# A change to a kernel

A Trainium2 kernel in Tile for eight cores. Each change is traced through the code before it is run; then its result is given, and at the end why.

## The inputs

From the reference program:

~~~python
kernel_name = 'mk_conv_attn_hybrid_d2_conv_nchw384_bd3b13'
~~~

The reference program's inputs, by name, type and shape, before any split over the cores:

~~~text
x: bfloat16 [8, 384, 32, 32]
L0_conv_norm_w: bfloat16 [384]
L0_conv_in_proj_w: bfloat16 [768, 384]
L0_conv_conv1d_w: bfloat16 [384, 4]
L0_conv_conv1d_b: bfloat16 [384]
L0_conv_x_proj_w: bfloat16 [56, 384]
L0_conv_dt_proj_w: bfloat16 [384, 24]
L0_conv_dt_proj_b: bfloat16 [384]
L0_conv_A_log: bfloat16 [384, 16]
L0_conv_D_param: bfloat16 [384]
L0_conv_out_proj_w: bfloat16 [384, 384]
L0_conv_scale_mod: bfloat16 [1]
L0_conv_dw_w: bfloat16 [384, 3, 3]
L0_conv_dw_b: bfloat16 [384]
L0_conv_res_scale: bfloat16 [1]
L1_attn_Wq: bfloat16 [384, 384]
L1_attn_bq: bfloat16 [384]
L1_attn_Wk: bfloat16 [384, 384]
L1_attn_bk: bfloat16 [384]
L1_attn_Wv: bfloat16 [384, 384]
L1_attn_bv: bfloat16 [384]
L1_attn_Wo: bfloat16 [384, 384]
L1_attn_bo: bfloat16 [384]
L1_ffn_c_fc_1: bfloat16 [1536, 32]
L1_ffn_c_fc_2: bfloat16 [1, 12]
L1_ffn_c_proj_1: bfloat16 [32, 1536]
L1_ffn_c_proj_2: bfloat16 [12, 1]
~~~

## The kernel

This version passes the check below.

~~~python
from contextlib import ExitStack
import concourse.bass as bass
from concourse import mybir
ACT = mybir.ActivationFunctionType
ALU = mybir.AluOpType
AX = mybir.AxisListType
ET = mybir.EngineType
BF = mybir.dt.bfloat16
F32 = mybir.dt.float32
PSUM = bass.MemoryType.PSUM
C, T, N, R, H = 384, 1024, 16, 24, 6
J = 3
CHUNKS = [(0, 512), (512, 256), (768, 256)]
POSTS = {"P": [(0, 256), (256, 256), (512, 256), (896, 128)], "Q": [(768, 128)]}
P0 = "L0_conv_"
EXPLN = "natural_log_exp_and_others"
def input_shard_spec():
    return {"x": (("core_a", "core_b", "hbm"), None, None, None)}
def rev(ap):
    return ap[:, ::-1]
def pipe(items, stages, deep, mark=None):
    n, k = len(items), len(stages)
    held = [None] * n
    if deep:
        for step in range(n + k - 1):
            for s in range(k - 1, -1, -1):
                i = step - s
                if 0 <= i < n:
                    held[i] = stages[s](items[i], held[i])
            yield mark
        return
    for i in range(n):
        held[i] = stages[0](items[i], None)
        if k > 2 and i:
            stages[2](items[i - 1], held[i - 1])
        yield mark
        held[i] = stages[1](items[i], held[i])
        yield
    if k > 2:
        stages[2](items[-1], held[-1])
        yield
class Plan:
    def __init__(self):
        self.clk = {k: 0.0 for k in "VAGP"}
        self.rd = {}
        self.acc = {}
        self.slot = {}
        self.fill = None
        self.m = 0.0
    def reset(self):
        self.__init__()
    def alloc(self, tile, ring, bufs):
        name = tile[:].tensor.name
        ring.append(name)
        self.slot[name] = self.acc.get(ring[-1 - bufs], 0.0) if len(ring) > bufs else 0.0
        return tile
    def cost(self, key, nm, out, ins, n):
        if key == "P":
            return n * 0.53
        if key == "A":
            return n * 0.86 + 70
        if key == "G":
            return n * 2.03 + 60
        if nm == "tensor_tensor_scan":
            return n * 2.13 + 40
        slow = any(a.space == PSUM or a.dtype == F32 for a in [out] + ins)
        return n * (1.05 if slow else 0.56) + 60
    def keep_busy(self, start, a):
        t = max(self.rd.get(v.tensor.name, 0.0) for v in a[1:3])
        if start:
            t = max(t, self.slot.get(a[0].tensor.name, 0.0))
        while t - self.clk["P"] > 150:
            self.fill()
            self.clk["P"] += 80
    def note(self, key, nm, a, k):
        aps = [v for v in list(a) + list(k.values()) if hasattr(v, "tensor") and hasattr(v, "free_size")]
        if not aps or nm == "dma_start":
            self.clk[key] += 60
            return
        out = k["out"] if "out" in k else aps[0]
        ins = [v for v in aps if v is not out]
        n = max(v.free_size() for v in aps) if nm == "reduce_max" else out.free_size()
        t = self.clk[key]
        for v in ins:
            t = max(t, self.rd.get(v.tensor.name, 0.0))
        if key == "P" and k.get("start"):
            t = max(t, self.slot.pop(out.tensor.name, 0.0))
        f = t + self.cost(key, nm, out, ins, n)
        self.clk[key] = f
        self.rd[out.tensor.name] = f + (180 if key == "P" else 120)
        for v in aps:
            self.acc[v.tensor.name] = f + 100
        self.m = max(self.m, f + 150)
class Eng:
    def __init__(self, e, key, plan):
        self.e, self.key, self.plan = e, key, plan
    def __getattr__(self, nm):
        f = getattr(self.e, nm)
        def g(*a, **k):
            if self.key == "P" and self.plan.fill is not None:
                self.plan.keep_busy(k.get("start"), a)
            r = f(*a, **k)
            self.plan.note(self.key, nm, a, k)
            return r
        return g
def kernel(tc, ins, outs):
    nc = tc.nc
    plan = Plan()
    V, A, G, PE = (Eng(e, k, plan) for e, k in ((nc.vector, "V"), (nc.scalar, "A"), (nc.gpsimd, "G"), (nc.tensor, "P")))
    SP = nc.sync
    out = outs[0]
    X = {k: v[tuple(slice(None) for _ in v.shape)] for k, v in ins.items()}
    es, es_bw, es_pro, es_main = ExitStack(), ExitStack(), ExitStack(), ExitStack()
    pool = lambda st, name, bufs=1, **k: st.enter_context(tc.tile_pool(name=name, bufs=bufs, **k))
    con = pool(es, "con")
    dram = pool(es, "dram", 1, space=bass.MemoryType.DRAM)
    bw = pool(es_bw, "bw", 1, side="right")
    dAp = pool(es_bw, "dAp", 3, side="right")
    hp = pool(es_bw, "hp", 3, side="right")
    cbp = pool(es_bw, "cbp", 4, side="right")
    pro = pool(es_pro, "pro")
    where = {k: pro for k in ("win", "c1w", "xpw", "dtw", "c1d", "upad", "winT", "xpT", "dtT")}
    where.update({k: bw for k in ("wo_m", "pj1", "fc1", "dww", "dwd", "xpad", "uf", "ub", "dl1", "duT1",
                                  "Dd", "f2", "p2")})
    def T_(shape, dt, name):
        return where.get(name, con).tile(shape, dt, name=name)
    x_sb = T_([128, J, T], BF, "x_sb")
    xin = X["x"][0].rearrange("c h w -> c (h w)").rearrange("(j p) t -> p j t", p=128)
    for j in range(J):
        [SP, A, G][j].dma_start(out=x_sb[:, j, :], in_=xin[:, j, :])
    win = T_([128, 6, C], BF, "win")
    wr = X[P0 + "in_proj_w"].rearrange("(m p) c -> p m c", p=128)
    SP.dma_start(out=win[:, :3, :], in_=wr[:, :3, :])
    A.dma_start(out=win[:, 3:, :], in_=wr[:, 3:, :])
    def col(name, key, w=1, eng=SP):
        t = T_([128, J, w], BF, name)
        src = X[key]
        if len(src.shape) == 1:
            a = src.rearrange("(j p o) -> p j o", p=128, o=1)
        elif len(src.shape) == 2:
            a = src.rearrange("(j p) k -> p j k", p=128)
        else:
            a = src.rearrange("(j p) a b -> p j (a b)", p=128)
        eng.dma_start(out=t[:], in_=a)
        return t
    normw = col("normw", P0 + "norm_w", 1, A)
    c1w = col("c1w", P0 + "conv1d_w", 4, SP)
    c1b = col("c1b", P0 + "conv1d_b", 1, G)
    xpw = T_([56, C], BF, "xpw")
    A.dma_start(out=xpw[:], in_=X[P0 + "x_proj_w"])
    dtw = col("dtw", P0 + "dt_proj_w", R, G)
    dtb = col("dtb", P0 + "dt_proj_b", 1, G)
    alog = col("alog", P0 + "A_log", N)
    Dp = col("Dp", P0 + "D_param")
    dww = col("dww", P0 + "dw_w", 9)
    dwb = col("dwb", P0 + "dw_b")
    wo_m = col("wo_m", P0 + "out_proj_w", C)
    bq = col("bq", "L1_attn_bq")
    bk = col("bk", "L1_attn_bk")
    bv = col("bv", "L1_attn_bv")
    bo = col("bo", "L1_attn_bo")
    Wq = col("Wq", "L1_attn_Wq", C)
    Wk = col("Wk", "L1_attn_Wk", C)
    Wv = col("Wv", "L1_attn_Wv", C)
    Wo = col("Wo", "L1_attn_Wo", C)
    fc1 = T_([128, 12, 32], BF, "fc1")
    SP.dma_start(out=fc1[:], in_=X["L1_ffn_c_fc_1"].rearrange("(m p) i -> p m i", p=128))
    pj1 = T_([32, 1536], BF, "pj1")
    SP.dma_start(out=pj1[:], in_=X["L1_ffn_c_proj_1"])
    sc2 = T_([128, 2], BF, "sc2")
    SP.dma_start(out=sc2[:, 0:1], in_=X[P0 + "scale_mod"].rearrange("(a b) -> a b", a=1).broadcast_to([128, 1]))
    SP.dma_start(out=sc2[:, 1:2], in_=X[P0 + "res_scale"].rearrange("(a b) -> a b", a=1).broadcast_to([128, 1]))
    f2 = T_([128, 12], BF, "f2")
    SP.dma_start(out=f2[:], in_=X["L1_ffn_c_fc_2"].broadcast_to([128, 12]))
    p2 = T_([128, 12], BF, "p2")
    SP.dma_start(out=p2[:], in_=X["L1_ffn_c_proj_2"].rearrange("a b -> b a").broadcast_to([128, 12]))
    ident = T_([128, 128], BF, "ident")
    G.memset(ident[:], 1.0)
    G.affine_select(out=ident[:], in_=ident[:], pattern=[[-1, 128]], base=0, channel_multiplier=1,
                    compare_op=ALU.is_equal, fill=0.0)
    ones = T_([128, 128], BF, "ones")
    V.memset(ones[:], 1.0)
    eps6 = T_([128, 1], F32, "eps6")
    V.memset(eps6[:], 1e-6)
    eps5 = T_([128, 1], F32, "eps5")
    V.memset(eps5[:], 1e-5)
    def f32col(src, name, w=1):
        t = T_([128, J, w], F32, name)
        V.tensor_copy(t[:], src[:])
        return t
    dtb_f, c1b_f, dwb_f, bo_f, bk_f = (f32col(a, n) for a, n in (
        (dtb, "dtb_f"), (c1b, "c1b_f"), (dwb, "dwb_f"), (bo, "bo_f"), (bk, "bk_f")))
    bq_f = T_([128, J, 1], F32, "bq_f")
    V.tensor_scalar(bq_f[:], bq[:], 0.125, None, ALU.mult)
    negA = T_([128, J, N], F32, "negA")
    def diag(name, src, w, eng=V):
        t = T_([128, J, w, 128], BF, name)
        for j in range(J):
            for k in range(w):
                eng.tensor_scalar(t[:, j, k, :], ident[:], src[:, j, k:k + 1], None, ALU.mult)
        return t
    c1d = diag("c1d", c1w, 4)
    upad = T_([128, J, T + 6], BF, "upad")
    xpad = T_([128, J, 34, 34], BF, "xpad")
    G.memset(xpad[:], 0.0)
    G.memset(upad[:, :, 0:3], 0.0)
    G.memset(upad[:, :, T + 3:T + 6], 0.0)
    sz = T_([128, J, T], BF, "sz")
    uf = T_([128, J, T], BF, "uf")
    ub = T_([128, J, T], BF, "ub")
    dl = [T_([128, J, T], F32, "dl%d" % d) for d in range(2)]
    duT = [T_([128, 8, C], BF, "duT%d" % d) for d in range(2)]
    Bt = [T_([128, 8, N], F32, "Bt%d" % d) for d in range(2)]
    cdram = [dram.tile([N, T], BF, name="cdram%d" % d) for d in range(2)]
    winT = T_([128, J, 2 * C], BF, "winT")
    xpT = T_([128, J, 56], BF, "xpT")
    dtT = T_([R, C], BF, "dtT")
    ybs = T_([128, J, T], BF, "ybs")
    woT = T_([128, J, C], BF, "woT")
    RT = T_([128, 2, C], BF, "RT")
    Rm = T_([128, J, 128], BF, "Rm")
    fcT = T_([128, 1536], BF, "fcT")
    pjT = T_([128, 12, 128], BF, "pjT")
    bo2 = T_([128, J, 1], F32, "bo2")
    mts = T_([128, 128], BF, "mts")
    mst = T_([128, 128], BF, "mst")
    rsd = T_([128, 128], BF, "rsd")
    cs = T_([128, 1], F32, "cs")
    H2 = [slice(0, 512), slice(512, 1024)]
    x32 = lambda ap: ap.rearrange("p (a b) -> p a b", b=32)
    xn = lambda j, hf: xpad[:, j, 1 + hf * 16:17 + hf * 16, 1:33]
    with tc.tile_pool(name="ps0", bufs=6, space=PSUM) as ps0:
        def pm(dt=F32, w=512):
            return ps0.tile([128, w], dt, name="pm", tag="pm")
        sq = pro.tile([128, J, T], BF, name="sq")
        lnv = pro.tile([128, T], F32, name="lnv")
        rstd = pro.tile([128, T], F32, name="rstd")
        for j in range(J):
            V.tensor_tensor(sq[:, j, :], x_sb[:, j, :], x_sb[:, j, :], ALU.mult)
        A.preload_act_table_set(EXPLN)
        for s in H2:
            ss = pm()
            for j in range(J):
                PE.matmul(ss[:], ones[:], sq[:, j, s], start=(j == 0), stop=(j == J - 1))
            A.activation(lnv[:, s], ss[:], ACT.Ln, bias=eps6[:], scale=1.0 / C)
            A.activation(rstd[:, s], lnv[:, s], ACT.Exp, scale=-0.5)
        A.activation(negA[:], alog[:], ACT.Exp)
        V.tensor_scalar(negA[:], negA[:], -1.0, None, ALU.mult)
        for m in range(6):
            tp = pm(BF, 1024)
            for j in range(J):
                PE.transpose(tp[:, j * 128:(j + 1) * 128], win[:, m, j * 128:(j + 1) * 128], ident[:])
            (V.tensor_copy if m % 2 else A.copy)(
                winT[:, :, m * 128:(m + 1) * 128], tp[:, :C].rearrange("p (j e) -> p j e", j=J))
        tp = pm(BF, 1024)
        for j in range(J):
            PE.transpose(tp[:, j * 128:j * 128 + 56], xpw[:, j * 128:(j + 1) * 128], ident[:56, :56])
        V.tensor_copy(xpT[:], tp[:, :C].rearrange("p (j e) -> p j e", j=J)[:, :, :56])
        tp = pm(BF, 1024)
        for j in range(J):
            PE.transpose(tp[:R, j * 128:(j + 1) * 128], dtw[:, j, :], ident[:])
        V.tensor_copy(dtT[:], tp[:R, :C])
        for j in range(J):
            for hf in range(2):
                V.scalar_tensor_tensor(xn(j, hf), x32(x_sb[:, j, H2[hf]]), normw[:, j, :], x32(rstd[:, H2[hf]]),
                                       ALU.mult, ALU.mult)
        for m in range(J):
            for hf in range(2):
                ps = pm()
                for j in range(J):
                    PE.matmul(x32(ps[:]), winT[:, j, m * 128:(m + 1) * 128], xn(j, hf),
                              start=(j == 0), stop=(j == J - 1))
                V.tensor_copy(upad[:, m, 3 + hf * 512:3 + hf * 512 + 512], ps[:])
        def conv(d, u):
            for m in range(J):
                for hf in range(2):
                    ps = pm()
                    for k in range(4):
                        o = hf * 512 + (k if d == 0 else 6 - k)
                        PE.matmul(ps[:], c1d[:, m, k, :], upad[:, m, o:o + 512], start=(k == 0), stop=(k == 3))
                    A.activation(u[:, m, H2[hf]], ps[:], ACT.Silu, bias=c1b_f[:, m, :])
        def xproj(d, u):
            dtr = pro.tile([R, T], BF, name="dtr", bufs=2)
            crow = pro.tile([N, T], BF, name="crow", bufs=2)
            for s in H2:
                ps = pm()
                for j in range(J):
                    PE.matmul(ps[:R, :], xpT[:, j, :R], u[:, j, s], start=(j == 0), stop=(j == J - 1))
                V.tensor_copy(dtr[:, s], ps[:R, :])
            ps = pm()
            for c in range(8):
                for j in range(J):
                    PE.matmul(ps[:, c * N:(c + 1) * N], u[:, j, c * 128:(c + 1) * 128], xpT[:, j, R:R + N],
                              start=(j == 0), stop=(j == J - 1))
            V.tensor_copy(Bt[d][:].rearrange("p c n -> p (c n)"), ps[:, :8 * N])
            for s in H2:
                ps = pm()
                for j in range(J):
                    PE.matmul(ps[:N, :], xpT[:, j, R + N:], u[:, j, s], start=(j == 0), stop=(j == J - 1))
                V.tensor_copy(crow[:, s], ps[:N, :])
            SP.dma_start(out=cdram[d][:, :], in_=crow[:])
            for j in range(J):
                for s in H2:
                    ps = pm()
                    PE.matmul(ps[:], dtT[:, j * 128:(j + 1) * 128], dtr[:, s], start=True, stop=True)
                    A.activation(dl[d][:, j, s], ps[:], ACT.Softplus, bias=dtb_f[:, j, :])
        def mkdu(d, u, cp):
            for j in range(J):
                du = pro.tile([128, T], BF, name="du", bufs=2)
                V.tensor_tensor(du[:], dl[d][:, j, :], u[:, j, :], ALU.mult)
                tp = pm(BF, 1024)
                for c in range(8):
                    PE.transpose(tp[:, c * 128:(c + 1) * 128], du[:, c * 128:(c + 1) * 128], ident[:])
                cp(duT[d][:, :, j * 128:(j + 1) * 128], tp[:].rearrange("p (c e) -> p c e", c=8))
        conv(1, ub)
        conv(0, uf)
        for m in range(J):
            for hf in range(2):
                ps = pm()
                for j in range(J):
                    PE.matmul(x32(ps[:]), winT[:, j, C + m * 128:C + (m + 1) * 128], xn(j, hf),
                              start=(j == 0), stop=(j == J - 1))
                A.activation(sz[:, m, H2[hf]], ps[:], ACT.Silu)
        xproj(1, ub)
        xproj(0, uf)
        mkdu(1, ub, V.tensor_copy)
        mkdu(0, uf, A.copy)
    es_pro.close()
    dgc = pool(es, "dgc", 1)
    main = pool(es_main, "main", 1, reuse_waits="tile")
    dg1 = main.tile([128, 8, N, 128], BF, name="dg1")
    def mkdiag(eng, dst, bt):
        if eng is G:
            G.affine_select(out=dst, in_=bt[:, :, None].broadcast_to([128, N, 128]),
                            pattern=[[0, N], [-1, 128]], base=0, channel_multiplier=1,
                            compare_op=ALU.is_equal, fill=0.0)
        else:
            for n in range(N):
                V.tensor_scalar(dst[:, n, :], ident[:], bt[:, n:n + 1], None, ALU.mult)
    for c in range(8):
        mkdiag((G, V)[c % 2], dg1[:, c], Bt[1][:, c, :])
    Dd = diag("Dd", Dp, 1, G)
    G.tensor_scalar(rsd[:], ident[:], sc2[:, 1:2], 0.5, ALU.mult, ALU.mult)
    G.tensor_tensor(cs[:], sc2[:, 0:1], sc2[:, 1:2], ALU.mult)
    for m_, sg_ in ((mts, 1), (mst, -1)):
        G.memset(m_[:], 0.0)
        G.affine_select(out=m_[:], in_=m_[:], pattern=[[-sg_, 128]], base=0, channel_multiplier=sg_,
                        compare_op=ALU.is_ge, fill=-1e30)
    dwd = diag("dwd", dww, 9, V)
    for k, src in enumerate((f2, p2)):
        V.tensor_copy(RT[:, k, :].rearrange("p (a b) -> p a b", b=12), src[:, None, :].broadcast_to([128, 32, 12]))
        G.affine_select(out=RT[:, k, :], in_=RT[:, k, :], pattern=[[1, C]], base=0, channel_multiplier=-12,
                        compare_op=ALU.is_ge, fill=0.0)
        G.affine_select(out=RT[:, k, :], in_=RT[:, k, :], pattern=[[-1, C]], base=11, channel_multiplier=12,
                        compare_op=ALU.is_ge, fill=0.0)
    G.memset(fcT[:], 0.0)
    G.memset(pjT[:], 0.0)
    G.memset(Rm[:], 0.0)
    class Tile_:
        pass
    def mk(d, j, n, t0, L, h, init, k):
        t = Tile_()
        t.d, t.j, t.n, t.t0, t.L, t.h, t.init, t.k = d, j, n, t0, L, h, init, k
        return t
    def feed(t, px, dgs):
        t.cb = cbp.tile([128, t.L], BF, name="cb", tag="cb")
        SP.dma_start(out=t.cb[:], in_=cdram[t.d][t.n:t.n + 1, t.t0:t.t0 + t.L].broadcast_to([128, t.L]))
        t.dA = dAp.tile([128, t.L], F32, name="dA", tag="dA")
        A.activation(t.dA[:], dl[t.d][:, t.j, t.t0:t.t0 + t.L], ACT.Exp, scale=negA[:, t.j, t.n:t.n + 1])
        t.xp = px.tile([128, t.L], F32, name="xp", tag="xp")
        for c in range(t.L // 128):
            PE.matmul(t.xp[:, c * 128:(c + 1) * 128],
                      duT[t.d][:, t.t0 // 128 + c, t.j * 128:(t.j + 1) * 128], dgs(c)[:, t.n, :],
                      start=True, stop=True)
    def scan(t):
        if t.h is None:
            t.h = hp.tile([128, t.L], BF, name="h", tag="h")[:]
        if t.d == 1:
            V.tensor_tensor_scan(rev(t.h), rev(t.dA[:]), rev(t.xp[:]), 0.0, ALU.mult, ALU.add)
        else:
            V.tensor_tensor_scan(t.h, t.dA[:], t.xp[:], t.init, ALU.mult, ALU.add)
    def ymul(t, eng):
        t.pr = hp.tile([128, t.L], BF, name="pr", tag="pr")
        eng.tensor_tensor(t.pr[:], t.h, t.cb[:], ALU.mult)
    def yred(t, py, start, stop):
        for o in range(0, t.L, 512):
            w = min(512, t.L - o)
            PE.matmul(py[:, o:o + w], ident[:], t.pr[:, o:o + w], start=start, stop=stop)
    def run(tiles, px, dgs, before, after, pull, look=1, lag=2, dve_every=8):
        n = len(tiles)
        for i in range(min(look, n)):
            feed(tiles[i], px, dgs)
        for i in range(n + lag):
            if i + look < n:
                feed(tiles[i + look], px, dgs)
            if i < n:
                scan(tiles[i])
            if 1 <= i <= n:
                t = tiles[i - 1]
                ymul(t, V if t.k % dve_every == dve_every - 1 else G)
            if i >= lag:
                t = tiles[i - lag]
                if t.n == 0:
                    before(t.j)
                yred(t, t_py[0], start=t.first, stop=t.d == 0 and t.n == N - 1)
                if t.n == N - 1:
                    after(t.j)
            pull(i)
    t_py = [None]
    with tc.tile_pool(name="px", bufs=2, space=PSUM) as px, tc.tile_pool(name="py", bufs=1, space=PSUM) as pyp, \
            tc.tile_pool(name="pm1", bufs=2, space=PSUM) as pm1, tc.manual_schedule(
                engines={ET.PE, ET.DVE, ET.Activation, ET.Pool}):
        def pm(dt=F32, w=512):
            return pm1.tile([128, w], dt, name="pm", tag="pm")
        A.preload_act_table_set(EXPLN)
        def bg_bwd():
            for j in range(J):
                tp = pm(BF, 1024)
                for o in range(J):
                    PE.transpose(tp[:, o * 128:(o + 1) * 128], wo_m[:, o, j * 128:(j + 1) * 128], ident[:])
                A.activation(woT[:, j, :], tp[:, :C], ACT.Copy, scale=cs[:])
                yield
            tp = pm(BF, 1024)
            for j in range(J):
                PE.transpose(tp[:, j * 32:(j + 1) * 32], RT[:32, 0, j * 128:(j + 1) * 128], ident[:32, :32])
            yield
            A.copy(Rm[:, :, :32], tp[:, :96].rearrange("p (j i) -> p j i", j=J))
            for q in range(2):
                tp = pm(BF, 1024)
                for m in range(6):
                    PE.transpose(tp[:32, m * 128:(m + 1) * 128], fc1[:, q * 6 + m, :], ident[:])
                yield
                A.copy(fcT[:32, q * 768:(q + 1) * 768], tp[:32, :768])
            tp = pm(BF, 1024)
            for m in range(12):
                PE.transpose(tp[:, m * 32:(m + 1) * 32], pj1[:, m * 128:(m + 1) * 128], ident[:32, :32])
            yield
            A.copy(pjT[:, :, :32], tp[:, :384].rearrange("p (m i) -> p m i", m=12))
            pb = pm()
            for m in range(J):
                for j in range(J):
                    PE.matmul(pb[:, m:m + 1], Wo[:, j, m * 128:(m + 1) * 128], bv[:, j, :],
                              start=(j == 0), stop=(j == J - 1))
            yield
            V.tensor_tensor(bo2[:].rearrange("p j o -> p (j o)"), pb[:, :J],
                            bo_f[:].rearrange("p j o -> p (j o)"), ALU.add)
            th = bw.tile([128, J, T], BF, name="th")
            hb = bw.tile([128, J, 1], F32, name="hb")
            V.tensor_scalar(hb[:], dwb_f[:], 0.5, None, ALU.mult)
            for j in range(J):
                for hf in range(2):
                    ps = pm()
                    for kk in range(9):
                        dy, dx = kk // 3, kk % 3
                        PE.matmul(x32(ps[:]), dwd[:, j, kk, :],
                                  xpad[:, j, hf * 16 + dy:hf * 16 + dy + 16, dx:dx + 32],
                                  start=(kk == 0), stop=(kk == 8))
                        if kk == 4:
                            yield
                    yield
                    A.activation(th[:, j, H2[hf]], ps[:], ACT.Identity, bias=hb[:, j, :], scale=0.5)
            yield
            A.activation(th[:], th[:], ACT.Tanh)
            A.preload_act_table_set(EXPLN)
            yield
            yield
            for j in range(J):
                for hf in range(2):
                    s = H2[hf]
                    V.scalar_tensor_tensor(x32(th[:, j, s]), x32(th[:, j, s]), 1.0, xn(j, hf), ALU.add, ALU.mult)
                    yield
                    ps = pm()
                    PE.matmul(ps[:], rsd[:], th[:, j, s], start=True, stop=False)
                    PE.matmul(ps[:], ident[:], x_sb[:, j, s], start=False, stop=True)
                    yield
                    A.copy(x_sb[:, j, s], ps[:])
        bg = bg_bwd()
        dg0 = [dgc.tile([128, N, 128], BF, name="dg0_%d" % c) for c in range(4)]
        def pull(i):
            next(bg, None)
            if i in (12, 20, 28, 36):
                c = i // 8 - 1
                mkdiag(G, dg0[c][:], Bt[0][:, c, :])
        def before(j):
            t_py[0] = pyp.tile([128, T], F32, name="py", tag="py")
        def after(j):
            py = t_py[0]
            for s in H2:
                PE.matmul(py[:, s], Dd[:, j, 0, :], ub[:, j, s], start=False, stop=False)
                PE.matmul(py[:, s], Dd[:, j, 0, :], uf[:, j, s], start=False, stop=True)
            A.copy(ybs[:, j, :], py[:])
        tiles = [mk(1, j, n, 0, T, None, 0.0, j * N + n) for j in range(J) for n in range(N)]
        for t in tiles:
            t.first = t.n == 0
        run(tiles, px, lambda c: dg1[:, c], before, after, pull)
        for _ in bg:
            pass
    es_main.close()
    es_bw.close()
    es_sc = ExitStack()
    wk = pool(es, "wk", 1, reuse_waits="tile")
    banks = {}
    for k, n_ in (("a", 1), ("s", 1), ("x", 1), ("r", 1)):
        banks[k] = [(pool(es, "pm_" + k, 1, space=PSUM, reuse_waits="tile"), "pm_" + k, 1)]
    px = pool(es_sc, "px2", 3, space=PSUM, reuse_waits="tile")
    pyp = pool(es_sc, "py2", 1, space=PSUM, reuse_waits="tile")
    rings, turn = {}, {}
    def pm(k="s", dt=F32, w=512):
        turn[k] = turn.get(k, -1) + 1
        p, tag, n_ = banks[k][turn[k] % len(banks[k])]
        return plan.alloc(p.tile([128, w], dt, name=tag, tag=tag), rings.setdefault(tag, []), n_)
    def deep(k):
        return len(banks[k]) > 1
    def W_(shape, dt, name, bufs=1):
        return wk.tile(shape, dt, name=name, tag=name, bufs=bufs)
    hst = W_([128, J, N], BF, "hst")
    vx = W_([128, 8, H, 65], BF, "vx")
    qz = W_([97, H, T], BF, "qz")
    ctx = W_([128, J, T], BF, "ctx")
    gt = ybs
    kz = W_([97, H, T], BF, "kz")
    mb_ = [W_([128, 8], BF, "mb%d" % i) for i in range(2)]
    class Stream:
        def __init__(s, name, gen):
            s.name, s.gen, s.fin, s.blocked, s.last = name, gen, 0.0, False, None
        def pull(s):
            plan.m = 0.0
            r = next(s.gen, "end")
            s.fin = max(s.fin, plan.m)
            s.last = "sync" if r == "sync" else None
            return r
    streams = []
    PRIO = {"R": -3000, "X": -1500, "S": 0, "P": 2000, "Q": 2000}
    SLACK = {None: 1500, "sync": 200}
    def unblock(t):
        for o in streams:
            if o.blocked:
                o.blocked, o.fin = False, max(o.fin, t)
    def step():
        c = [s for s in streams if not s.blocked and (not gm[0] or s.name == "P")]
        if not fin[0]:
            v = plan.clk["V"]
            if plan.clk["A"] - 2500 > v or plan.clk["P"] - 1500 > v:
                return False
            c = [s for s in c if s.fin - SLACK[s.last] <= v]
        if not c:
            return False
        s = min(c, key=lambda s: s.fin + PRIO[s.name])
        r = s.pull()
        if r == "wait":
            s.blocked = True
            return True
        if r == "end":
            streams.remove(s)
        unblock(s.fin)
        return True
    fin, gm, now, pend = [False], [False], [0], []
    def evac(dst, src, scale=None, bias=None):
        n_ = dst.free_size()
        if plan.clk["V"] + n_ * 1.05 + (60 if fin[0] else 3000) < plan.clk["A"] + n_ * 0.86 + 70:
            if bias is None and scale is None:
                V.tensor_copy(dst, src)
            elif bias is None:
                V.tensor_scalar(dst, src, scale, None, ALU.mult)
            elif scale is None:
                V.tensor_scalar(dst, src, bias, None, ALU.add)
            else:
                V.tensor_scalar(dst, src, scale, bias, ALU.mult, ALU.add)
            return
        if bias is None:
            A.activation(dst, src, ACT.Copy, scale=1.0 if scale is None else scale)
        else:
            A.activation(dst, src, ACT.Identity, bias=bias, scale=1.0 if scale is None else scale)
    def evac_r(dst, src, L, m, ts, bias=None):
        ps, plain = src
        if not plain:
            evac(dst, ps[:, :L], None, bias)
        elif bias is None:
            V.tensor_tensor(dst, ps[:, :L], x_sb[:, m, ts], ALU.add)
        else:
            V.scalar_tensor_tensor(dst, ps[:, :L], bias, x_sb[:, m, ts], ALU.add, ALU.add)
    def layernorm(src, L, res, kb, q):
        xc = W_([128, J, L], BF, "xc" + q)
        xh = W_([128, J, L], BF, "xh" + q)
        nm = W_([128, L], BF, "nm" + q)
        rs = W_([128, L], BF, "rs" + q)
        lv = W_([128, L], F32, "lv" + q)
        ps = pm(kb)
        for j in range(J):
            PE.matmul(ps[:, :L], ones[:], src[:, j, :], start=(j == 0), stop=(j == J - 1))
        yield
        A.activation(nm[:], ps[:, :L], ACT.Copy, scale=-1.0 / C)
        yield "sync"
        V.tensor_tensor(xc[:], src, nm[:, None, :].broadcast_to([128, J, L]), ALU.add)
        V.tensor_tensor(xh[:], xc[:], xc[:], ALU.mult)
        yield
        yield
        ps = pm(kb)
        for j in range(J):
            PE.matmul(ps[:, :L], ones[:], xh[:, j, :], start=(j == 0), stop=(j == J - 1))
        yield
        A.activation(lv[:], ps[:, :L], ACT.Ln, bias=eps5[:], scale=1.0 / C)
        A.activation(rs[:], lv[:], ACT.Exp, scale=-0.5)
        yield "sync"
        V.tensor_tensor(xh[:], xc[:], rs[:, None, :].broadcast_to([128, J, L]), ALU.mult)
        res.append(xh)
        yield
        yield
    def pre(t0, L):
        ts = slice(t0, t0 + L)
        def mm(m, _):
            ps = pm("r")
            for j in range(J):
                PE.matmul(ps[:, :L], woT[:, j, m * 128:(m + 1) * 128], gt[:, j, ts], start=(j == 0),
                          stop=fin[0] and j == J - 1)
            if not fin[0]:
                PE.matmul(ps[:, :L], ident[:], x_sb[:, m, ts], start=False, stop=True)
            return ps, fin[0]
        yield from pipe(range(J), [mm, lambda m, ps: evac_r(x_sb[:, m, ts], ps, L, m, ts)], deep("r"))
        r = []
        yield from layernorm(x_sb[:, :, ts], L, r, "r", "r")
        xh = r[0]
        def proj(it, _):
            kind, m = it
            ps = pm("r")
            if kind == "v":
                for j in range(J):
                    PE.matmul(ps[:, :C], xh[:, j, m * 128:(m + 1) * 128], Wv[:, j, :],
                              start=(j == 0), stop=(j == J - 1))
            else:
                w = Wk if kind == "k" else Wq
                for j in range(J):
                    PE.matmul(ps[:, :L], w[:, j, m * 128:(m + 1) * 128], xh[:, j, :],
                              start=(j == 0), stop=(j == J - 1))
            return ps
        def pevac(it, ps):
            kind, m = it
            if kind == "v":
                evac(vx[:, t0 // 128 + m, :, :64], ps[:, :C].rearrange("p (h e) -> p h e", h=H))
                return
            for hh in range(2):
                p = slice(hh * 64, hh * 64 + 64)
                if kind == "k":
                    evac(kz[:64, 2 * m + hh, ts], ps[p, :L], None, bk_f[p, m, :])
                else:
                    evac(qz[:64, 2 * m + hh, ts], ps[p, :L], 0.125, bq_f[p, m, :])
        yield from pipe([("k", 0), ("q", 0), ("k", 1), ("q", 1), ("k", 2), ("q", 2)]
                        + [("v", c) for c in range(L // 128)], [proj, pevac], deep("r"))
    def maxi(b):
        S = 128 * b + 128
        np_ = (S + 511) // 512
        mx = W_([128, H, 2], F32, "mx", 2)
        mb = mb_[b % 2]
        q_ = slice(b * 128, b * 128 + 128)
        items = [(h, pc, pc * 512, min(S, pc * 512 + 512), pc == np_ - 1) for h in range(H) for pc in range(np_)]
        def sc(it, _):
            h, pc, s0, s1, lastp = it
            ps = pm("x")
            if lastp:
                PE.matmul(ps[:, s1 - s0 - 128:s1 - s0], ident[:], mts[:], start=True, stop=False,
                          skip_group_check=True)
            PE.matmul(ps[:, :s1 - s0], qz[:96, h, q_], kz[:96, h, s0:s1],
                      start=not lastp, stop=True, skip_group_check=True)
            return ps
        def rmax(it, ps):
            h, pc, s0, s1, lastp = it
            V.reduce_max(mx[:, h, pc:pc + 1], ps[:, :s1 - s0], axis=AX.X)
            if lastp and h == H - 1:
                if np_ == 2:
                    V.tensor_tensor(mx[:, :, 0], mx[:, :, 0], mx[:, :, 1], ALU.max)
                V.tensor_scalar(mb[:, :H], mx[:, :, 0], -1.0, None, ALU.mult)
        yield from pipe(items, [sc, rmax], deep("x"), "sync")
        yield
        tp = pm("x", BF, 1024)
        for h in range(H):
            PE.transpose(tp[:1, h * 128:(h + 1) * 128], mb[:, h:h + 1], ident[:])
        yield
        evac(qz[96:97, :, q_], tp[:1, :C * 2].rearrange("p (h t) -> p h t", h=H))
        yield
    def attn(b):
        nsb = b + 1
        q_ = slice(b * 128, b * 128 + 128)
        items = [(h, s0, min(s0 + 4, nsb)) for h in range(H) for s0 in range(0, nsb, 4)]
        hold = []
        def st(it, _):
            h, s0, s1 = it
            ps = pm()
            for sb in range(s0, s1):
                d_ = ps[:, (sb - s0) * 128:(sb - s0 + 1) * 128]
                dgl = sb == nsb - 1
                if dgl:
                    PE.matmul(d_, ident[:], mst[:], start=True, stop=False, skip_group_check=True)
                PE.matmul(d_, kz[:, h, sb * 128:(sb + 1) * 128], qz[:, h, q_],
                          start=not dgl, stop=True, skip_group_check=True)
            return ps
        def ex(it, ps):
            h, s0, s1 = it
            w = (s1 - s0) * 128
            pt = W_([128, 512], BF, "pt", 3)
            A.activation(pt[:, :w], ps[:, :w], ACT.Exp)
            return pt
        def pv(it, pt):
            h, s0, s1 = it
            if not hold:
                hold.append(pm("a"))
            for sb in range(s0, s1):
                PE.matmul(hold[0][:, h * 65:h * 65 + 65], pt[:, (sb - s0) * 128:(sb - s0 + 1) * 128], vx[:, sb, h, :],
                          start=(h == 0 and sb == 0), stop=(h == H - 1 and sb == nsb - 1), skip_group_check=True)
        yield from pipe(items, [st, ex, pv], deep("s"))
        yield "sync"
        rl = W_([128, H], F32, "rl", 2)
        cn = W_([128, H, 64], BF, "cn", 2)
        a = hold[0][:, :H * 65].rearrange("p (h e) -> p h e", h=H)
        V.reciprocal(rl[:], a[:, :, 64])
        V.tensor_tensor(cn[:], a[:, :, :64], rl[:, :, None].broadcast_to([128, H, 64]), ALU.mult)
        yield
        yield
        tp = pm("s", BF, 1024)
        src = cn[:].rearrange("p h e -> p (h e)")
        for j in range(J):
            PE.transpose(tp[:, j * 128:(j + 1) * 128], src[:, j * 128:(j + 1) * 128], ident[:])
        yield
        evac(ctx[:, :, q_], tp[:, :C].rearrange("p (j t) -> p j t", j=J))
        yield
    def post(t0, L, kp, q):
        ts = slice(t0, t0 + L)
        def wo(m, _):
            ps = pm(kp)
            for j in range(J):
                PE.matmul(ps[:, :L], Wo[:, j, m * 128:(m + 1) * 128], ctx[:, j, ts], start=(j == 0),
                          stop=fin[0] and j == J - 1)
            if not fin[0]:
                PE.matmul(ps[:, :L], ident[:], x_sb[:, m, ts], start=False, stop=True)
            return ps, fin[0]
        yield from pipe(range(J), [wo, lambda m, ps: evac_r(x_sb[:, m, ts], ps, L, m, ts, bo2[:, m, :])],
                        deep(kp))
        r = []
        yield from layernorm(x_sb[:, :, ts], L, r, kp, q)
        xh = r[0]
        ps = pm(kp)
        for j in range(J):
            PE.matmul(ps[:, :L], Rm[:, j, :], xh[:, j, :], start=(j == 0), stop=(j == J - 1))
        yield
        xr = W_([128, L], BF, "xr" + q)
        evac(xr[:], ps[:, :L])
        yield
        g = W_([128, 12, L], BF, "g" + q)
        gp = 512 // L
        def up(m):
            ps = pm(kp)
            for a in range(gp):
                PE.matmul(ps[:, a * L:(a + 1) * L], fcT[:, (gp * m + a) * 128:(gp * m + a + 1) * 128], xr[:],
                          start=True, stop=True)
            return ps
        n_ = 12 // gp
        gm[0] = True
        nb = 2 if deep(kp) else 1
        first = [up(m) for m in range(nb)]
        for m in range(n_):
            A.activation(g[:, gp * m:gp * m + gp, :].rearrange("p a t -> p (a t)"), first[m][:, :gp * L], ACT.Gelu)
            if not fin[0]:
                yield
            if m + nb < n_:
                first.append(up(m + nb))
        gm[0] = False
        A.preload_act_table_set(EXPLN)
        yield
        yield
        yield
        ps = pm(kp)
        for m in range(12):
            PE.matmul(ps[:, :L], pjT[:, m, :], g[:, m, :], start=(m == 0), stop=(m == 11))
        yield
        pr = W_([128, L], BF, "prj" + q)
        evac(pr[:], ps[:, :L])
        yield
        ob = W_([128, J, L], BF, "ob" + q)
        def dn(m, _):
            ps = pm(kp)
            PE.matmul(ps[:, :L], RT[:, 1, m * 128:(m + 1) * 128], pr[:], start=True, stop=fin[0])
            if not fin[0]:
                PE.matmul(ps[:, :L], ident[:], x_sb[:, m, ts], start=False, stop=True)
            return ps, fin[0]
        yield from pipe(range(J), [dn, lambda m, ps: evac_r(ob[:, m, :], ps, L, m, ts)], deep(kp))
        yield
        every = W_([128, 8, J * L], BF, "every", 2)
        with tc.collective(replica_groups=[list(range(8))], shared_outs=[every[:]], sems=1) as cc:
            (recv,) = cc.sems
            inc = cc.remote_dma_broadcast_einops(every[:], ob[:].rearrange("p j t -> p (j t)"), remote_sem=recv,
                                                 repeat="R p f -> S p R f")
            cc.wait_inc(recv, inc, acquire=[every[:]])
        def stores():
            for q in range(8):
                SP.dma_start(out=out[q].rearrange("c h w -> c (h w)").rearrange("(j p) t -> p j t", p=128)[:, :, ts],
                             in_=every[:, q, :].rearrange("p (j t) -> p j t", j=J))
        if fin[0]:
            stores()
        else:
            pend.append((now[0] + 12, stores))
        yield
    st_ = {"r": 0, "x": 0, "s": 0, "gt": 0}
    lock, hold_ = [None], [0]
    def s_R():
        yield from fills()
        for t0, L in CHUNKS:
            for o in range(0, L, 256):
                w = min(256, L - o)
                while st_["gt"] < (t0 + L) // 128 or lock[0] == "P":
                    yield "wait"
                lock[0] = "R"
                yield from pre(t0 + o, w)
                lock[0] = None
                st_["r"] = (t0 + o + w) // 128
                yield
        if fin[0]:
            banks["q"] = banks["r"]
    def s_X():
        for b in range(8):
            while st_["r"] <= b:
                yield "wait"
            yield from maxi(b)
            st_["x"] = b + 1
            yield
        if fin[0]:
            banks["p"].append(banks["x"].pop())
            idle = pm("x")
            plan.fill = lambda: nc.tensor.matmul(idle[:, :128], ident[:], ones[:], start=True, stop=True,
                                                 skip_group_check=True)
    def s_S():
        for b in range(8):
            while st_["x"] <= b:
                yield "wait"
            yield from attn(b)
            st_["s"] = b + 1
            yield
    def s_P(nm):
        for t0, L in POSTS[nm]:
            while st_["s"] < (t0 + L) // 128 or (not fin[0] and (lock[0] == "R" or now[0] > hold_[0])) or (nm == "Q" and "q" not in banks):
                yield "wait"
            kp = nm.lower() if fin[0] else "r"
            if kp == "r":
                lock[0] = "P"
            yield from post(t0, L, kp, nm)
            if kp == "r":
                lock[0] = None
            yield
    dgs_ = {}
    LOOKA = 5
    def mkdg(ci):
        t0, L = CHUNKS[ci]
        dgs_[ci] = [W_([128, N, 128], BF, "dgf", 4) for _ in range(L // 128)]
        for c in range(L // 128):
            mkdiag(G, dgs_[ci][c][:], Bt[0][:, t0 // 128 + c, :])
    class Grp:
        def __init__(s, ci, j, n0):
            s.ci, s.j, s.n0 = ci, j, n0
            s.t0, s.L = CHUNKS[ci]
            s.G = 512 // s.L
        def feedA(s):
            L, G_ = s.L, s.G
            s.cb = W_([128, G_, L], BF, "cb", 7)
            SP.dma_start(out=s.cb[:], in_=cdram[0][s.n0:s.n0 + G_, s.t0:s.t0 + L][None].broadcast_to([128, G_, L]))
            s.dA = W_([128, G_, L], F32, "dA", LOOKA + 1)
            for i in range(G_):
                A.activation(s.dA[:, i, :], dl[0][:, s.j, s.t0:s.t0 + L], ACT.Exp,
                             scale=negA[:, s.j, s.n0 + i:s.n0 + i + 1])
        def feedP(s):
            L, G_ = s.L, s.G
            s.xp = plan.alloc(px.tile([128, G_, L], F32, name="xp", tag="xp"), rings.setdefault("xp", []), 3)
            for i in range(G_):
                for c in range(L // 128):
                    PE.matmul(s.xp[:, i, c * 128:(c + 1) * 128],
                              duT[0][:, s.t0 // 128 + c, s.j * 128:(s.j + 1) * 128],
                              dgs_[s.ci][c][:, s.n0 + i, :], start=True, stop=True)
            if s.ci:
                PE.matmul(s.xp[:, 0, :128], duT[0][:, s.t0 // 128, s.j * 128:(s.j + 1) * 128],
                          dgs_[s.ci][0][:, s.n0, :], start=True, stop=True)
        def scan(s):
            s.h = W_([128, s.G, s.L], BF, "h", 4)
            for i in range(s.G):
                init = hst[:, s.j, s.n0 + i:s.n0 + i + 1] if s.ci else 0.0
                V.tensor_tensor_scan(s.h[:, i, :], s.dA[:, i, :], s.xp[:, i, :], init, ALU.mult, ALU.add)
        def ymul(s):
            s.pr = W_([128, s.G, s.L], BF, "pr", 3)
            (V if s.ci == 0 and s.n0 % 6 == 5 else G).tensor_tensor(s.pr[:], s.h[:], s.cb[:], ALU.mult)
            if s.ci + 1 < len(CHUNKS):
                A.copy(hst[:, s.j, s.n0:s.n0 + s.G], s.h[:, :, s.L - 1])
        def yred(s):
            L, ts = s.L, slice(s.t0, s.t0 + s.L)
            if s.n0 == 0:
                t_py[0] = pyp.tile([128, L], F32, name="py", tag="py")
                PE.matmul(t_py[0][:], ident[:], ybs[:, s.j, ts], start=True, stop=False)
            lastg = s.n0 + s.G == N
            for i in range(s.G):
                PE.matmul(t_py[0][:], ident[:], s.pr[:, i, :], start=False, stop=lastg and i == s.G - 1)
            if lastg:
                V.tensor_tensor(gt[:, s.j, ts], t_py[0][:], sz[:, s.j, ts], ALU.mult)
                if s.j == J - 1:
                    st_["gt"] = (s.t0 + L) // 128
                    unblock(plan.clk["V"])
    def fills():
        for h in range(H):
            A.activation(qz[64:96, h, :], x_sb[64:96, 0, :], ACT.Copy, scale=0.0)
            yield
            yield
        for h in range(H):
            A.activation(kz[64:96, h, :], x_sb[64:96, 0, :], ACT.Copy, scale=0.0)
            yield
            yield
            A.activation(kz[96:97, h, :], x_sb[96:97, 0, :], ACT.Copy, scale=0.0, bias=1.0)
            yield
            yield
    streams += [Stream(n_, g_) for n_, g_ in (("R", s_R()), ("X", s_X()), ("S", s_S()), ("P", s_P("P")), ("Q", s_P("Q")))]
    with tc.manual_schedule(engines={ET.PE, ET.DVE, ET.Activation, ET.Pool}):
        A.preload_act_table_set(EXPLN)
        dgs_[0] = dg0
        V.memset(vx[:, :, :, 64:65], 1.0)
        groups = [Grp(ci, j, n0) for ci in range(len(CHUNKS)) for j in range(J)
                  for n0 in range(0, N, 512 // CHUNKS[ci][1])]
        plan.reset()
        LOOK, LAG = 2, 2
        nextA = 0
        ng = len(groups)
        seen = {}
        for i in range(-LOOK, ng + LAG):
            while nextA < ng and nextA <= i + (1 if gm[0] else LOOKA):
                groups[nextA].feedA()
                nextA += 1
            if i + LOOK < ng:
                groups[i + LOOK].feedP()
            if 0 <= i < ng:
                g_ = groups[i]
                g_.scan()
                seen[g_.ci] = seen.get(g_.ci, 0) + 1
                if seen[g_.ci] == 8 and g_.ci + 1 < len(CHUNKS):
                    mkdg(g_.ci + 1)
            if 1 <= i <= ng:
                groups[i - 1].ymul()
            if LAG <= i:
                groups[i - LAG].yred()
            if 0 <= i < ng:
                now[0] = i
                hold_[0] = max(k for k in range(ng) if groups[k].ci == g_.ci) - 20
                if g_.ci == len(CHUNKS) - 1:
                    hold_[0] = ng
                while pend and pend[0][0] <= i:
                    pend.pop(0)[1]()
                while step():
                    pass
                if i + 1 == ng or groups[i + 1].ci != groups[i].ci:
                    print("PULLS", groups[i].ci, st_)
        for _, f in pend:
            f()
    es_sc.close()
    es_f = ExitStack()
    for k in "sxr":
        banks[k].append((pool(es_f, "pf_" + k, 1, space=PSUM, reuse_waits="tile"), "pf_" + k, 1))
    banks["p"] = [(pool(es_f, "pf_p", 1, space=PSUM, reuse_waits="tile"), "pf_p", 1)]
    fin[0] = True
    unblock(0.0)
    with tc.manual_schedule(engines={ET.PE, ET.DVE, ET.Activation, ET.Pool}):
        while step():
            pass
    assert not streams
    es_f.close()
    es.close()
~~~

## The check

Each version is built for the chip and then run in the instruction-level simulator with its race detector on. The run must end, and the outputs must be finite and agree with the reference within bounds. A version can fail by a data race, a semaphore race, a deadlock, NaN or inf, wrong values, a read of memory that it has not written, or a refusal by the build. The simulator fills memory that was never written with NaN and refuses most reads of bytes that still belong to an earlier tile. Tile gives a tile its slot at its first write; tiles of one tag take their slots in the order in which the code first writes them, while other ready work may be reordered; a deadlock over slots is found when the kernel is built.

## Change 1, to the kernel above

~~~diff
--- before.py
+++ after.py
@@ -11,7 +11,7 @@
 C, T, N, R, H = 384, 1024, 16, 24, 6
 J = 3
 CHUNKS = [(0, 512), (512, 256), (768, 256)]
-POSTS = {"P": [(0, 256), (256, 256), (512, 256), (896, 128)], "Q": [(768, 128)]}
+POSTS = {"P": [(0, 256), (256, 256), (896, 128)], "Q": [(512, 256), (768, 128)]}
 P0 = "L0_conv_"
 EXPLN = "natural_log_exp_and_others"
 def input_shard_spec():
@@ -835,7 +835,7 @@
             yield
     def s_P(nm):
         for t0, L in POSTS[nm]:
-            while st_["s"] < (t0 + L) // 128 or (not fin[0] and (lock[0] == "R" or now[0] > hold_[0])) or (nm == "Q" and "q" not in banks):
+            while st_["s"] < (t0 + L) // 128 or not fin[0] or (nm == "Q" and "q" not in banks):
                 yield "wait"
             kp = nm.lower() if fin[0] else "r"
             if kp == "r":
~~~

### Trace

1. Hunk 1 changes `POSTS`: the span (512, 256) moves from "P" to "Q". Thus `post(512, 256, kp, "Q")` uses tags `xcQ`, `xhQ`, `nmQ`, `rsQ`, `lvQ`, `xrQ`, `gQ`, `prjQ`, `obQ` at L = 256. Hunk 2 replaces the lock/hold test in `s_P` by `not fin[0]`; it touches the order of posts, bank "r", `pend` and `lock`.

2. Coverage of hunk 1: P does 0–255, 256–511, 896–1023; Q does 512–767, 768–895. Together these are all 1024 columns, once each. `gp = 512 // L` is 2 at L = 256, `n_` = 6; at 128 it is 4 and 3. Both occur already in P, so shapes stay legal.

3. Does the larger L in Q cost space? `W_` makes tag = name, and a tag is sized to the largest tile with it. Q previously had L = 128 only. At L = 256, in bytes per partition: xc 1536, xh 1536, nm 512, rs 512, lv 1024, xr 512, g 12·256·2 = 6144, prj 512, ob 1536; total 13,824. At 128 it was 6,912. Growth is 6,912 bytes, so the total needs adding up.

4. Pools alive beside `wk`: `con` and `dgc`; `pro`, `main` and the right-side pools are closed. `con`: x_sb, sz, ybs, duT0 at 6144 each = 24,576; dl0 12,288; Wq/Wk/Wv/Wo 9,216; Bt 1,024; woT 2,304; RT 1,536; Rm 768; fcT and pjT 6,144; ident, ones, three masks 1,280; negA 192; alog 96; twenty small columns at 32 = 640. Sum 60,064. `dgc`: four of 4,096 = 16,384. Subtotal 76,448.

5. `wk` without Q: hst 96, vx 6,240, qz 12,288, kz 12,288, ctx 6,144, mb 64 = 37,120. R tags 5,120. P tags 13,824. mx 128, pt 3,072, rl 64, cn 1,536 = 4,800. every 2·12,288 = 24,576. dgf 4·4,096 = 16,384. cb 7,168, dA 6·2,048 = 12,288, h 4,096, pr 3,072 = 26,624. Sum 128,448.

6. Old total: 76,448 + 128,448 + 6,912 = 211,808. The Trainium skill's SBUF page gives 224 KiB active per partition and about 208 KiB usable after the DMA-descriptor scratch: 212,992 bytes. The old kernel fits with 1,184 spare, consistent with its passing. New total: 218,720, which is 5,728 over. Small padding choices cannot recover that much.

7. Could something shrink in exchange? P keeps two posts of 256, so its tags keep their size. `every` keeps 12,288 per slot because posts of 256 remain. No `bufs` changed. The Q tags and P tags have separate names, so they do not share slots. `reuse_waits="tile"` concerns reuse of a pool's space by another; its exact effect is not printed, but nothing in the code closes `wk` before `es.close()`.

8. Does hunk 2 hang the tracing? During the scan P and Q yield "wait", become `blocked`, and `step` excludes them until `unblock`, which follows another stream's progress; each inner loop ends. The last `yred`, at i = ng + 1, runs when no `step` follows, so R's final chunk is still open when `fin[0] = True`. R then sets `banks["q"]`, and `unblock(0.0)` releases P and Q. S reaches 8, so all five spans run.

9. Banks and `gm` after `fin`: `kp` is "p" or "q", so bank "r" is never taken by P and `lock` stays None or "R". With `fin[0]` true the Gelu loop has no yield, so `gm` is false again before any other stream is pulled, although `step` names only "P". `pend` stays empty and `stores()` follows each collective directly, so a third `every` tile comes after the first one's readers in code order.

10. Residual path: with `fin[0]` true, `wo` and `dn` omit the identity matmul and return plain = True; `evac_r` adds `x_sb`. The values close on that.

11. Forecast: scheduling and arithmetic look sound; the riskiest item is the doubled Q working set. By the printed sizes `wk` cannot fit beside `con` and `dgc`, which is met while building, before anything executes. The residual doubt is whether the builder's exact limit is the 208 KiB figure. Refusal for lack of space is the expected first failure.

Verdict before the run: the build refuses it (chance of passing: 14 in 100).

### Result

The version was refused by the build.

~~~text
ValueError: Not enough space for pool "wk" with 138.9375 kb per partition, max_allocated=0 in MemoryType.SB. There was 133.1875 kb per partition left
Pool allocated at kernel.py:142
~~~

## Trying a fix

Step 6 found this fault; with steps 3 and 5, it gives "wk" 142,272 bytes, the message's 138.9375 kb. Against 133.1875 kb left, 5,888 bytes must go. The second `every` slot gives 12,288 and leaves the new `POSTS` and `not fin[0]` intact.

~~~diff
--- before.py
+++ after.py
@@ -784,5 +784,5 @@
         yield from pipe(range(J), [dn, lambda m, ps: evac_r(ob[:, m, :], ps, L, m, ts)], deep(kp))
         yield
-        every = W_([128, 8, J * L], BF, "every", 2)
+        every = W_([128, 8, J * L], BF, "every", 1)
         with tc.collective(replica_groups=[list(range(8))], shared_outs=[every[:]], sems=1) as cc:
             (recv,) = cc.sems
~~~

"wk" falls to 129,984 bytes against 136,384 left, so 6,400 stay spare. Every post now runs with `fin[0]` true, and no yield separates the `every` tile from its `stores()`, so its readers precede the next tile in code order on all cores. The new risk is earlier reuse of a remotely written slot; five posts over two slots already needed such reuse. A fault in the new interleaving of P and Q could still be hidden. Chance of passing: 83 in 100.

The patched version passed the check.

The run confirms that "wk" now fits and that the new `POSTS` and `not fin[0]` pass; the patched version was not run on a chip. The patch cures the fault by lowering the space asked for. It gives up the second `every` slot, so one post's broadcast can no longer land while the previous post's `stores()` still read. Scan-phase tags could instead live in a pool closed by `es_sc.close()`, with the post tags in one opened afterwards.

## Why change 1 failed

The deciding rule comes from `W_`: it uses the name as tag, and a tag's slot is as large as the largest tile with that tag. Every tag of `wk` keeps its own slots until `es.close()`, even when the phases of two tags do not overlap. Before the change only `(768, 128)` was in `"Q"`, so `wk` came to 135,360 bytes, 1,024 under the space left.

On a chip. The build refuses this version, so no program exists and nothing reaches a chip.

The trace in hindsight. The forecast was right, by the real cause. Steps 3, 5 and 6 decided it: the 128,448 for the rest of `wk`, the old 6,912 of the Q tags and their growth of another 6,912 add up to the message's figure to the byte.

Step 6 is false in two numbers. "1,184 spare" should be 1,024 (136,384 − 135,360), and "5,728 over" should be 5,888 (142,272 − 136,384). The gap is 160 bytes: step 4's 76,448 recounts correctly from the printed tiles, yet with the 133.1875 KiB left it makes 212,832, not 212,992. The printed code does not show where the 160 go.

The result answers step 11's doubt for `wk`, which had 136,384 bytes left; because of the 160 bytes it does not show whether the builder's whole limit is exactly 208 KiB. The order, banks and residuals of steps 8 to 10 could not run in the refused version. They ran in the patched version, which passed, and no second fault showed.

To carry over. When a change moves a larger span to a stream whose tiles are tagged by stream name, add up every tag of that stream at its new largest size against the space left. Check also whether a large tag holds more slots than its order of use needs, and whether tags of phases that never overlap are held in one pool.
